# A change to a kernel

A Trainium2 kernel in raw Bass. Each change is traced through the code before it is run; then its result is given, and at the end why.

## The inputs

From the reference program:

~~~python
kernel_name = 'mk_perceiver_d2_seqx_r4_6d7c9e'
~~~

The reference program's inputs, by name, type and shape:

~~~text
x: float32 [1, 128, 256]
ctx_1024: float32 [1, 12544, 256]
mask_BxSxS2_ff1: float32 [1, 128, 12544]
L0_xattn_Wq: float32 [256, 256]
L0_xattn_bq: float32 [256]
L0_xattn_Wk: float32 [256, 256]
L0_xattn_bk: float32 [256]
L0_xattn_Wv: float32 [256, 256]
L0_xattn_bv: float32 [256]
L0_attn_ln1_w: float32 [256]
L0_attn_ln1_b: float32 [256]
L0_attn_q_w: float32 [64, 256]
L0_attn_q_b: float32 [64]
L0_attn_k_w: float32 [64, 256]
L0_attn_k_b: float32 [64]
L0_attn_v_w: float32 [256, 256]
L0_attn_v_b: float32 [256]
L0_attn_o_w: float32 [256, 256]
L0_attn_o_b: float32 [256]
L0_attn_ln2_w: float32 [256]
L0_attn_ln2_b: float32 [256]
L0_attn_f1_w: float32 [1024, 256]
L0_attn_f1_b: float32 [1024]
L0_attn_f2_w: float32 [256, 1024]
L0_attn_f2_b: float32 [256]
L0_ffn_w_gate: float32 [1024, 256]
L0_ffn_w_up: float32 [1024, 256]
L0_ffn_w_down: float32 [256, 1024]
L1_xattn_Wq: float32 [256, 256]
L1_xattn_bq: float32 [256]
L1_xattn_Wk: float32 [256, 256]
L1_xattn_bk: float32 [256]
L1_xattn_Wv: float32 [256, 256]
L1_xattn_bv: float32 [256]
L1_xattn_Wo: float32 [256, 256]
L1_xattn_bo: float32 [256]
L1_attn_time_decay: float32 [256]
L1_attn_time_first: float32 [256]
L1_attn_time_mix: float32 [256]
L1_attn_combined_mix: float32 [256]
L1_attn_Wk: float32 [256, 256]
L1_attn_Wv: float32 [256, 256]
L1_attn_Wr: float32 [256, 256]
L1_attn_Wo: float32 [256, 256]
L1_ffn_w1: float32 [1024, 256]
L1_ffn_conv_w: float32 [1024, 1, 3]
L1_ffn_conv_b: float32 [1024]
L1_ffn_w2: float32 [256, 1024]
~~~

## The kernel

This version passes the check below. Parts that the changes do not touch are left out, as marked.

~~~python
from contextlib import ExitStack
import concourse.bass as bass
from concourse import mybir
ALU = mybir.AluOpType
ACT = mybir.ActivationFunctionType
F32 = mybir.dt.float32
BF16 = mybir.dt.bfloat16
AX_X = mybir.AxisListType.X
P = 128
D = 256
DC = D // P
H = 16
HD = D // H
SK = 12544
TILES = 7
KB = TILES * P
NB = SK // KB
HALF = KB // 2
VW = 32
FF = 1024
FC = FF // P
FEAT = 64
QKV = 2 * FEAT + D
ROUND = 12582912.0
MASK_SCALE = 1e-4
# ... lines 26 to 29 left out
SPLIT = 3
SECOND_AT = 0
def perceiver(nc, a, out):
    with ExitStack() as ctx:
        def sb(name, shape, dt=F32):
            return ctx.enter_context(nc.sbuf_tensor(name, shape, dt))
        signals = {}
        def sig(name):
            if name not in signals:
                signals[name] = ctx.enter_context(nc.semaphore(name))
            return signals[name]
        ps_scores = ctx.enter_context(nc.psum_tensor("ps_scores", [P, 4, 512], F32))
        ps_max = ctx.enter_context(nc.psum_tensor("ps_max", [P, 2, 512], F32))
        ps_proj = ctx.enter_context(nc.psum_tensor("ps_proj", [P, 512], F32))
        ps_out = ctx.enter_context(nc.psum_tensor("ps_out", [P, 512], F32))
# ... lines 45 to 49 left out
        k_high = [sb(f"k_high{b}", [P, DC, KB], BF16) for b in range(2)]
        values = [sb(f"values{b}", [P, TILES, H, VW]) for b in range(2)]
        probs = sb("probs", [P, 4, 8 * P])
        q_pad = sb("q_pad", [P, DC, 2 * P])
        q_high = sb("q_high", [P, DC, 2, P], BF16)
        unread = sb("unread", [P, 2, HALF], BF16)
        tile_max = sb("tile_max", [P, H, 2])
# ... lines 57 to 62 left out
        acc = sb("acc", [P, H, HD + 1])
        rden = sb("rden", [P, H])
        ident = sb("ident", [P, P])
# ... lines 66 to 70 left out
        wk = [sb(f"wk{l}", [P, DC, D]) for l in range(2)]
        wv = [sb(f"wv{l}", [P, DC, D]) for l in range(2)]
# ... lines 73 to 79 stand in the diff
        stat = sb("stat", [P, 64])
# ... lines 81 to 87 stand in the diff
            at, got = 0, []
            for n in sizes:
                got.append(r[:, at:at + n])
                at += n
            assert at <= r.shape[1]
# ... lines 93 to 95 left out
        w_qkv, w_o, w_f1, w_f2, b_qkv, b_o, b_f2 = cut(room_w, [DC * QKV, DC * D, DC * FF, FC * D, QKV, D, D])
        w_qkv, w_o, w_f1, w_f2 = three(w_qkv), three(w_o), three(w_f1), three(w_f2, FC)
        w_kvro = cut(room_w, [4 * DC * D])[0].rearrange("p (w c n) -> p w c n", w=4, c=DC)
        qf, qz = cut(room_t, [D, 2 * D])
        a0, a1, z, feat, feat_e, feat_t, att, vone, tmp = cut(room_t, [D, D, QKV, P, P, DC * P, P, D + 2, D])
# ... lines 101 to 103 left out
        dd, ee = cut(masks, [4 * DC * P, 4 * DC * P])
        hp, hc, hs = [three(x, FC) for x in cut(masks, [FC * (P + 2), FC * P, FC * P])]
        hq, hqt = [x.bitcast(BF16) for x in cut(room_t, [FF // 2, FF // 2])]
        b_f1, conv_w, conv_b = small[:, 0:8], small[:, 8:32].rearrange("p (c w) -> p c w", c=FC), small[:, 32:40]
# ... lines 108 to 113 stand in the diff
        def w_stage(n):
            at = 2 * FF * n if n < 3 else 4 * DC * D + 2 * FF * (n - 3)
            return room_w[:, at:at + 2 * FF]
# ... lines 117 to 128 left out
        def is_split(m):
            return m in (NB, NB + 1)
# ... lines 131 to 154 left out
        def scores_in(T, half):
            if is_last(T // TILES) and T % TILES % 2 and half == 0:
                return ps_max[:, :, :]
            return ps_scores[:, 2 * half:2 * half + 2, :]
        def pair_bank(i):
            return (ps_scores[:, 0:2, :], ps_scores[:, 2:4, :], ps_max[:, :, :])[i % 3]
        def max_of(m, j):
            c, half, zz, g = j // 16, j // 8 % 2, j // 4 % 2, j % 4
# ... lines 163 to 168 stand in the diff
            return m < NB and (t == LAST_AT or m > 0 and t == SUMS_AT)
        def before_mask(m, t, count):
            return 0 if late_bank(m, t) else count if m == 0 or m >= NB else min(count, 1)
        LAST_AT, SUMS_AT, WEIGHTS_AT = 5, 1, 2
        def count_at(m, t):
            l, n = divmod(m, NB)
            own, now, ahead = (0, 0, 0), (0, 0, 0), (0, 0, 0)
            first, middle = SCORED_AT[l][t], WEIGHED_AT[l][t]
            if m == NB:
                own = (3, 3, 2) if t < SPLIT - 1 else own
                now = ((0, 0, 0), (0, 0, 0), (2, 2, 2), (2, 2, 2), (2, 2, 2), (2, 2, 2), (2, 0, 2))[t]
            elif m == NB + 1:
# ... lines 181 to 187 stand in the diff
                ahead = (0, 0, 2) if t == LAST_AT else (first, middle, 2) if t > LAST_AT else ahead
            return own, now, ahead
        MAXIMA, MAX_BANK, MAX_AFTER = {}, {}, {}
        for l in range(2):
            done = {NB * l: (2 * H, H)[l]}
            read = {bank: 2 * H * NB * l + (2 * H, H)[l] for bank in range(2)}
            turn_of = 0
            for m in range(NB * l, NB * (l + 1)):
                for t in range(TILES):
                    counts = count_at(m, t)
                    MAXIMA[m, t] = []
                    for k in range(3):
                        here = []
                        for to, count in zip((m, m + 1, m + 2), counts):
                            at = done.get(to, 0)
# ... lines 203 to 226 left out
        def max_bank(m, j):
            if m == 0:
                return (ps_max[:, j % 2, :], ps_scores[:, j % 2, :])[1 - j // 2 % 2]
            return (ps_max[:, 0, :], ps_max[:, 1, :], ps_proj)[MAX_BANK[m, j]]
# ... lines 231 to 252 left out
        def _(sp):
# ... lines 254 to 256 left out
            def row(dst, name, n, said):
                sp.dma_start(dst, a[name].rearrange("(o n) -> o n", o=1).to_broadcast([P, n])).then_inc(sig(said), 16)
# ... lines 259 to 293 left out
            for n in range(3):
                sp.dma_start(w_stage(n), a[W_NAMES[n]]).then_inc(sig(f"tern_loaded{n}"), 16)
# ... lines 296 to 298 left out
            for m in range(BLOCKS):
# ... lines 300 to 304 left out
                    load_ctx(m + 3)
                if m == 0:
# ... lines 307 to 316 stand in the diff
                    col(t_decay, "L1_attn_time_decay")
                    col(t_first, "L1_attn_time_first")
                    col(t_mix, "L1_attn_time_mix")
                    col(c_mix, "L1_attn_combined_mix")
                    sp.dma_start(wo[:, :, :], a["L1_xattn_Wo"]).then_inc(sig("consts"), 16)
                    row(bo[:, :], "L1_xattn_bo", D, "consts")
                if m == NB - 1:
                    sp.wait_ge(sig("tern_rounded"), 3 * 3 * PIECES)
                    for dst, name in ((w_qkv, "L0_attn_qkv_w"), (w_o, "L0_attn_o_w"), (w_f1, "L0_attn_f1_w"), (w_f2, "L0_attn_f2_w")):
                        sp.dma_start(dst, a[name]).then_inc(sig("mid_weights"), 16)
# ... lines 327 to 335 stand in the diff
                    for n in (3, 4):
                        sp.dma_start(w_stage(n), a[W_NAMES[n]]).then_inc(sig(f"tern_loaded{n}"), 16)
            sp.wait_ge(sig("result"), 1)
            sp.dma_start(out, xs[0][:, :]).then_inc(sig("stored"), 16)
            sp.wait_ge(sig("stored"), 16)
        @block.gpsimd
        def _(pool):
# ... lines 343 to 345 left out
            nc.gpsimd.memset(ident[:, :], 0.0).then_inc(sig("pool_fill"), 1)
# ... lines 347 to 362 left out
            def bias(m, part):
# ... lines 364 to 367 left out
            def ternary(i):
# ... lines 369 to 375 left out
                if step == 0:
                    ins = nc.gpsimd.tensor_scalar(w, w, w_scale[:, n:n + 1], -1.0, ALU.mult, ALU.max)
                elif step == 1:
                    ins = nc.gpsimd.tensor_scalar(w, w, 1.0, ROUND, ALU.min, ALU.add)
                else:
                    ins = nc.gpsimd.tensor_scalar(tern[n][:, cols], w, ROUND, None, ALU.subtract)
# ... lines 382 to 385 left out
                nc.gpsimd.tensor_copy(k_high[m % 2][:, c, :], k_full[m % 3][:, c, :]).then_inc(sig("k_high"), 1)
# ... lines 387 to 412 left out
            for m in range(BLOCKS):
# ... lines 414 to 418 left out
                for t in range(TILES):
# ... lines 420 to 431 left out
                    if l == 0 and n + 1 < NB and t in (4, 6):
                        bias(m + 1, t // 5)
                if n == NB - 1:
                    decay_sums(stage(m, TILES - 1))
# ... lines 436 to 441 stand in the diff
            pool.wait_ge(sig("mix_made"), 3)
# ... lines 443 to 458 left out
            for k in (0, 2):
                for c in range(len(CONV_SPLIT), FC):
# ... lines 461 to 463 left out
                    nc.gpsimd.tensor_tensor(hc[:, c, :], hc[:, c, :], xn[:, 0:P], ALU.add).then_inc(sig("pool_conv"), 1)
# ... lines 465 to 467 left out
        def _(act):
# ... lines 469 to 471 left out
            def ln_root(k):
                act.wait_ge(sig("ln_var"), k + 1 - int(k > 1))
                nc.scalar.activation(stat[:, 9:10], stat[:, 7:8], ACT.Sqrt, bias=ln_eps).then_inc(sig("ln_std"), 1)
            def ln_root_twice(k):
                act.wait_ge(sig("ln_var"), k + 1)
                nc.scalar.activation(stat[:, 31:32], stat[:, 7:8], ACT.Sqrt, bias=ln_eps2, scale=1.0 + LN_EPS).then_inc(sig("ln_std"), 1)
                nc.scalar.activation(stat[:, 9:10], stat[:, 7:8], ACT.Sqrt, bias=ln_eps).then_inc(sig("ln_std"), 1)
            def root_table():
                act.wait_ge(sig("ones_set"), 1)
                nc.scalar.activation(stat[:, 30:31], ones[:, 0:1], ACT.Sqrt).then_inc(sig("table_loaded"), 1)
# ... lines 482 to 487 stand in the diff
                nc.scalar.activation(tern[n][:, :], w_stage(n), ACT.Abs, accum_out=w_sum[:, n:n + 1]).then_inc(sig("abs_sums"), 1)
            def keys_out(m, j, bank=ps_proj):
# ... lines 490 to 495 left out
                nc.scalar.activation(k_full[m % 3][:, oc, cols], bank[:, 0:HALF], ACT.Identity,
                                     bias=bk[m // NB][:, oc:oc + 1]).then_inc(sig("k_copied"), 1)
            def values_out(m, u, bank=ps_proj):
                act.wait_ge(sig("v_ready"), PAIRS * m + u + 1)
                at = tiles_of(u)
                need("pv_done", TILES * (m - 2) + at.stop)
                nc.scalar.copy(values[m % 2][:, at, :, 0:HD],
                               bank[:, 0:D * (at.stop - at.start)].rearrange("p (t h d) -> p t h d", h=H, d=HD)).then_inc(sig("v_copied"), 1)
# ... lines 504 to 548 left out
            def between_out(*units):
                for u in units:
                    what, m, j = BETWEEN[u]
                    (keys_out if what == "k" else values_out)(m, j, between_bank(u))
            for l in range(2):
# ... lines 554 to 560 left out
                nc.scalar.activation(q_high[:, :, :, :].rearrange("p c z q -> p (c z q)"), ps_max[:, 1, :], ACT.Identity,
                                     scale=1.0 if l else MASK_SCALE).then_inc(sig("q_copied"), 1)
# ... lines 563 to 611 left out
                if l == 0:
                    root_table()
# ... lines 614 to 631 stand in the diff
                        nc.scalar.activation(three(gelu, FC)[:, c, :], ps_scores[:, c // 4, 128 * (c % 4):128 * (c % 4) + 128],
                                             ACT.Gelu, bias=b_f1[:, c:c + 1]).then_inc(sig("gelu_ready"), 1)
# ... lines 634 to 637 left out
                    nc.scalar.activation(stat[:, 30:31], ones[:, 0:1], ACT.Silu).then_inc(sig("table_loaded"), 1)
                    between_out(7, 8)
                    act.wait_ge(sig("xq_turned"), 1)
                    nc.scalar.copy(bigt.bitcast(BF16)[:, 0:D], ps_max[:, 0, :].bitcast(BF16)[:, 0:D]).then_inc(sig("xq_ready"), 1)
                    for half in range(2):
                        act.wait_ge(sig("gate_ready"), half + 1)
                        act.wait_ge(sig("scales_made"), 2)
                        nc.scalar.activation(gelu[:, 512 * half:512 * (half + 1)], ps_scores[:, half, :], ACT.Silu,
                                             scale=stat[:, 20:21]).then_inc(sig("silu_ready"), 1)
                    between_out(9, 10, 11)
# ... lines 648 to 654 stand in the diff
            act.wait_ge(sig("turned_copied"), 7)
            nc.scalar.activation(three(xm)[:, 1, :], three(rt)[:, 1, 1:P + 1], ACT.Identity, scale=t_mix[:, 1:2]).then_inc(sig("xm_begun"), 1)
# ... lines 657 to 659 left out
            nc.scalar.activation(num, ps_scores[:, 2, 0:D], ACT.Exp, scale=-1.0).then_inc(sig("r_exp"), 1)
# ... lines 661 to 665 left out
            nc.scalar.activation(stat[:, 30:31], ones[:, 0:1], ACT.Silu).then_inc(sig("table_loaded"), 1)
            act.wait_ge(sig("gq_turned"), 1)
            nc.scalar.copy(xn_t[:, :, :].rearrange("p c t -> p (c t)").bitcast(BF16)[:, 0:D], ps_max[:, 0, :].bitcast(BF16)[:, 0:D]).then_inc(sig("gq_ready"), 1)
            for c in CONV_SPLIT:
                act.wait_ge(sig("hidden_ready"), c // 4 + 1)
                nc.scalar.activation(hc[:, c, :], hp[:, c, 1:P + 1], ACT.Identity, scale=conv_w[:, c, 1:2],
                                     bias=conv_b[:, c:c + 1]).then_inc(sig("conv_first"), 1)
# ... lines 673 to 682 left out
        def _(dve):
            links = [0]
            def link(ins):
                links[0] += 1
                ins.then_inc(sig("dve_link"), 1)
                dve.wait_ge(sig("dve_link"), links[0])
            def note(ins):
                links[0] += 1
                ins.then_inc(sig("dve_link"), 1)
            def out_(ins, name, value=1):
                ins.then_inc(sig(name), 1)
                dve.wait_ge(sig(name), value)
# ... lines 695 to 698 left out
            def ln(k, src, dst, then):
                link(v.bn_stats(stat[:, 0:6], src))
                v.bn_aggr(stat[:, 6:8], stat[:, 0:6]).then_inc(sig("ln_var"), 1)
                dve.wait_ge(sig("ln_std"), k + 1)
                link(v.reciprocal(stat[:, 10:11], stat[:, 9:10]))
                ins = v.tensor_scalar(dst, src, stat[:, 6:7], stat[:, 10:11], ALU.subtract, ALU.mult)
                if then:
# ... lines 706 to 711 stand in the diff
                ins.then_inc(sig("ln_var"), 1)
                dve.wait_ge(sig("ln_var"), k)
# ... lines 714 to 727 stand in the diff
                link(v.tensor_scalar(big_tmp, src, stat[:, 15:16], ROUND, ALU.mult, ALU.add))
                return v.tensor_scalar(dst, big_tmp, ROUND + 127.0, ROUND, ALU.min, ALU.subtract)
            def quant_halves(src, dst, w, at, arrived, name):
# ... lines 731 to 733 left out
                dve.wait_ge(sig("dve_link"), links[0])
# ... lines 735 to 737 left out
                for half in range(2):
                    cols = slice(512 * half, 512 * (half + 1))
                    rounded(src(half), tmp_big(FF)[:, cols], dst[:, cols]).then_inc(sig(name), 1)
                note(v.tensor_scalar(stat[:, at:at + 1], stat[:, 13:14], 1.0 / 127.0, w_inv[:, w:w + 1], ALU.mult, ALU.mult))
                dve.wait_ge(sig("dve_link"), links[0])
            def tmp_big(width):
                return probs[:, 0, 0:width]
            def maximum(m, j):
                c, half, zz, g = max_of(m, j)
# ... lines 747 to 749 left out
                dve.wait_ge(sig("max_ready"), J + 1)
                if m < NB:
                    if j % 8 == 0 and j < 16:
                        dve.wait_ge(sig(f"mask_n_loaded{m % 2}"), m // 2 * 16 + 16)
                    need("max_free", J - 1)
# ... lines 755 to 761 stand in the diff
                if i == 0:
# ... lines 763 to 769 stand in the diff
                dve.wait_ge(sig("max_free"), 2 * H * of + (H if first else 2 * H))
                ins = v.tensor_reduce(block_max[:, :], tile_max[:, :, 0:1] if first else tile_max[:, :, :], AX_X, ALU.max)
                if m < NB:
                    link(ins)
                    ins = v.tensor_scalar(block_max[:, :], block_max[:, :], 1 / MASK_SCALE, -1 / MASK_SCALE, ALU.mult, ALU.add)
                ins.then_inc(c, 1)
# ... lines 776 to 787 left out
            def late_sums():
                for n in (3, 4):
                    dve.wait_ge(sig(f"tern_loaded{n}"), 16)
                    v.tensor_reduce(w_sum[:, n:n + 1], w_stage(n), AX_X, ALU.add, apply_absolute_value=True).then_inc(sig("late_sums"), 1)
# ... lines 792 to 826 left out
            hd = lambda t: t.rearrange("p (h d) -> p h d", h=H)
            for l in range(2):
# ... lines 829 to 841 stand in the diff
                if l == 0:
                    for j in range(2 * H):
                        maximum(0, j)
                else:
                    for i in range(H // 2):
                        pair_maximum(NB, i)
                chain(NB * l)
                for n in range(NB):
                    m = NB * l + n
                    for t in range(TILES):
# ... lines 852 to 859 left out
                        for k, j in behind_scores[early:]:
                            maximum(k, j)
# ... lines 862 to 869 stand in the diff
                            weight_scales(ps_proj[:, 0:2], slice(3, 5), "late_w_sums")
                            late_ternary(3)
# ... lines 872 to 883 left out
                            chain(chained(m, t))
# ... lines 885 to 891 stand in the diff
                    link(v.bn_stats(stat[:, 0:6], x1))
# ... lines 893 to 927 stand in the diff
                    link(v.tensor_tensor(x2, ps_proj[:, 0:D], tmp, ALU.add))
                    ln_quant(4, x2, bigq.bitcast(BF16)[:, 0:D], (0, 1), 20, "xq_made")
                    def gated(half):
                        cols = slice(512 * half, 512 * (half + 1))
                        dve.wait_ge(sig("gate_ready"), 3 + half)
                        dve.wait_ge(sig("silu_ready"), 1 + half)
                        link(v.scalar_tensor_tensor(out=big[:, cols], in0=ps_scores[:, 2 + half, :], scalar=stat[:, 21:22],
                                                    in1=gelu[:, cols], op0=ALU.mult, op1=ALU.mult))
                    quant_halves(lambda half: big[:, 512 * half:512 * (half + 1)], bigq.bitcast(BF16), 2, 22, gated, "hq_made")
# ... lines 937 to 945 stand in the diff
            v.memset(three(aa)[:, :, 0:1], 0.0).then_inc(sig("mix_made"), 1)
# ... lines 947 to 953 left out
            dve.wait_ge(sig("turned_copied"), 7)
            r3, xm3, kk3, uk3, pm3 = three(rt), three(xm), three(kk), three(uk), three(pmax)
            for c in range(DC):
                now, before, after = r3[:, c, 1:P + 1], r3[:, c, 0:P], r3[:, c, 2:P + 2]
# ... lines 958 to 962 left out
                ins = v.scalar_tensor_tensor(out=xm3[:, c, :], in0=(before, after)[c], scalar=c_mix[:, c:c + 1], in1=xm3[:, c, :],
                                             op0=ALU.mult, op1=ALU.add)
                ins.then_inc(sig("xm_ready"), 1)
# ... lines 966 to 1029 left out
        def _(pe):
            mm, tr = nc.tensor.matmul, nc.tensor.transpose
            def need(name, value):
                if value > 0:
                    pe.wait_ge(sig(name), value)
            def turn(src, dst):
# ... lines 1036 to 1041 stand in the diff
                return last
            def ctx_ready(m):
                pe.wait_ge(sig(f"ctx_loaded{m % 3}"), (m // 3 + int(m % 3 > 0)) * 16)
            def values_in(m, u, bank=ps_proj):
                l, at = m // NB, tiles_of(u)
# ... lines 1047 to 1055 left out
            def keys_in(m, j, bank=ps_proj):
# ... lines 1057 to 1063 left out
                for c in range(DC):
                    last = mm(bank[:, 0:HALF], wk[l][:, c, P * oc:P * (oc + 1)], ctx_t[m % 3][:, c, HALF * half:HALF * (half + 1)],
                              start=(c == 0), stop=(c == DC - 1))
                last.then_inc(sig("k_ready"), 1)
# ... lines 1068 to 1075 stand in the diff
                    pe.wait_ge(sig("first_high"), 1 + j // (H // 2))
                elif j % H == 0:
                    pe.wait_ge(sig("k_high"), 2 * m + j // H)
# ... lines 1079 to 1084 left out
                else:
                    pe.wait_ge(sig("max_free"), MAX_AFTER[m, j])
                product(m, j, max_bank(m, j))
            def pair_maximum(m, i):
                if i == 0:
                    pe.wait_ge(sig("k_high"), 2 * m + 1)
# ... lines 1091 to 1095 left out
            def scores(m, t):
# ... lines 1097 to 1120 left out
                for g in range(4):
                    rows = slice(32 * g, 32 * (g + 1))
                    mm(banks[g], minus16[rows, :], max_rows[stage(m, t) % 2][rows, :], start=True, stop=True)
                for c in range(DC):
                    for g in range(4):
                        rows = slice(32 * g, 32 * (g + 1))
# ... lines 1127 to 1199 left out
            def idle_products(n, bank=ps_out):
                for _ in range(n):
                    mm(bank[:, 0:D], ident[:, :], wq[0][:, 0, :], start=True, stop=True)
# ... lines 1203 to 1207 left out
            for l in range(2):
# ... lines 1209 to 1255 left out
                for n in range(NB):
                    m = NB * l + n
                    for t in range(TILES):
# ... lines 1259 to 1276 left out
                        if (m, t) == (0, WEIGHTS_AT):
                            pe.wait_ge(sig("abs_sums"), 3)
                            mm(lent(m, t)[:, 0:3], ones[:, :], w_sum[:, 0:3], start=True, stop=True).then_inc(sig("w_sums"), 1)
                        if m == BLOCKS - 1 and t == LATE_AT:
                            proj_free(("w_scaled", 2))
                            pe.wait_ge(sig("late_sums"), 2)
# ... lines 1283 to 1289 stand in the diff
                    idle_products(2, ps_proj)
                weigh(NB * l + NB - 1, TILES - 1)
# ... lines 1292 to 1295 left out
                if l == 1:
                    idle_products(1, ps_max[:, 1, :])
                if l == 0:
                    between_in(0, 1, 2)
                pe.wait_ge(sig("acc_added"), STAGES_OF[l][1])
# ... lines 1301 to 1308 stand in the diff
                    for n in range(2):
                        last = tr(ps_max[0:FEAT, 0, P * n:P * (n + 1)], feat[:, FEAT * n:FEAT * (n + 1)], ident[:, :])
                    last.then_inc(sig("feat_turned"), 1)
                    pe.wait_ge(sig("feat_t_ready"), 1)
                    mm(ps_proj[:, 0:P], feat_t[0:FEAT, P:2 * P], feat_t[0:FEAT, 0:P], start=True, stop=True).then_inc(sig("att_ready"), 1)
                    pe.wait_ge(sig("att_masked"), 1)
                    pe.wait_ge(sig("v_one"), 1)
                    mm(ps_proj[:, 0:D + 1], att, vone[:, 0:D + 1], start=True, stop=True).then_inc(sig("num_ready"), 1)
                    between_in(4)
# ... lines 1318 to 1328 stand in the diff
                                      start=(k == 0), stop=(k == DC - 1))
                        last.then_inc(sig("f1_ready"), 1)
# ... lines 1331 to 1351 left out
                    for half in range(2):
                        pe.wait_ge(sig("hq_made"), half + 1)
                        for c in range(4):
                            at = 512 * half + P * c
                            last = tr(hidden_bank(half)[:, P * c:P * (c + 1)], xq[:, at:at + P], ident16[:, :])
                        last.then_inc(sig("hq_turned"), 1)
                    for c in range(FC):
                        pe.wait_ge(sig("hq_ready"), c // 4 + 1)
                        last = mm(ps_proj[:, 0:D], bigt.bitcast(BF16)[:, P * c:P * (c + 1)], tern[2][:, D * c:D * (c + 1)],
                                  start=(c == 0), stop=(c == FC - 1))
                    last.then_inc(sig("down_ready"), 1)
# ... lines 1363 to 1370 stand in the diff
            turn(xn, ps_max[:, 1, :]).then_inc(sig("turned"), 1)
            idle_products(4)
# ... lines 1373 to 1384 left out
            mm(ps_proj[:, 0:D], three(num)[:, 1, :], w_kvro[:, 3, 1, :], start=False, stop=True).then_inc(sig("rwkv_ready"), 1)
# ... lines 1386 to 1390 left out
            pe.wait_ge(sig("scales_made"), 3)
            tr(ps_proj[:, 0:P], stat[:, 24:25].to_broadcast([P, P]), ident[:, :]).then_inc(sig("step_rows"), 1)
# ... lines 1393 to 1468 left out
~~~

## The check

Each version is built for the chip and then run in the instruction-level simulator with its race detector on. The run must end, and the outputs must be finite and agree with the reference within bounds. A version can fail by a data race, a semaphore race, a deadlock, NaN or inf, wrong values, a read of memory that it has not written, or a refusal by the build. The simulator fills memory that was never written with NaN and refuses most reads of bytes that still belong to an earlier tile.

## Change 1, to the kernel above

~~~diff
--- before.py
+++ after.py
@@ -73,7 +73,7 @@
         wo = sb("wo", [P, DC, D])
         bq = [sb(f"bq{l}", [P, D]) for l in range(2)]
         bk = [sb(f"bk{l}", [P, DC]) for l in range(2)]
-        bv = [sb(f"bv{l}", [P, D]) for l in range(2)]
+        bv = sb("bv", [P, D])
         bo = sb("bo", [P, D])
         tern = [sb(f"tern{n}", [P, 2 * FF], BF16) for n in range(5)]
         small = sb("small", [P, 96])
@@ -81,7 +81,6 @@
         xs = [sb(f"x{n}", [P, D]) for n in range(2)]
         xn = sb("xn", [P, D])
         xn_t = sb("xn_t", [P, DC, P])
-        lnw = sb("lnw", [P, 2, D])
         room_w = sb("room_w", [P, DC * QKV + DC * D + DC * FF + FC * D + QKV + 2 * D])
         room_t = sb("room_t", [P, 2600])
         def cut(r, sizes):
@@ -108,6 +107,7 @@
         t_decay, t_first, t_mix, c_mix = (small[:, 40 + 2 * n:42 + 2 * n] for n in range(4))
         one_mix, decay_t, first_t = (small[:, 48 + 2 * n:50 + 2 * n] for n in range(3))
         w_sum, w_mean, w_scale = small[:, 56:61], small[:, 61:66], small[:, 66:71]
+        ln1_w, ln1_b, ln2_w, ln2_b, bv_t = (small[:, 80 + 2 * n:82 + 2 * n] for n in range(5))
         w_inv, ln_eps, ln_eps2 = small[:, 71:76], small[:, 77:78], small[:, 78:79]
         step_row = probs[:, 2, 0:P]
         W_NAMES = ["L0_ffn_w_gate", "L0_ffn_w_up", "L0_ffn_w_down", "L1_ffn_w1", "L1_ffn_w2"]
@@ -163,6 +163,12 @@
             return (half, c, zz, g) if is_split(m) else (c, half, zz, g)
         SCORED_AT = ((2, 1, 2, 1, 2, 1, 1), (2, 2, 2, 2, 2, 2, 2))
         WEIGHED_AT = ((0, 2, 0, 2, 0, 2, 2), (0, 2, 0, 2, 0, 0, 0))
+        def max_keys(m, half):
+            cut = SPLIT * P if is_split(m) else HALF
+            return slice(cut, KB) if half else slice(0, cut)
+        def max_width(m, half):
+            keys = max_keys(m, half)
+            return slice(0, keys.stop - keys.start)
         def sums_turned_in(m, t):
             return in_stage(m, t) == SUMS_AT and stage(m, t) > STAGES_OF[m // NB][0]
         def late_bank(m, t):
@@ -181,7 +187,7 @@
                 own = (2, 2, 0) if t == 0 else own
                 now = ((0, 0, 2), (2, 2, 2), (2, 2, 2), (2, 2, 2), (2, 2, 2), (3, 3, 0), (0, 0, 0))[t]
             elif m == 0:
-                now = (2, 2, 2) if t < LAST_AT else (0, 2, 0) if t == LAST_AT else now
+                now = (1, 2, 2) if t == WEIGHTS_AT else (2, 2, 2) if t < LAST_AT else (1, 2, 0) if t == LAST_AT else now
             elif n + 1 < NB and t <= LAST_AT:
                 now = (first, middle, 2 if t < LAST_AT else 0)
             if n + 2 < NB and m != NB:
@@ -307,10 +313,11 @@
                     load_q_weights(1)
                     load_k_weights(1)
                     load_v_weights(1)
-                    row(bv[0][:, :], "L0_xattn_bv", D, "consts")
-                    row(bv[1][:, :], "L1_xattn_bv", D, "consts")
-                    row(lnw[:, 0, :], "L0_attn_ln1_w", D, "consts")
-                    row(lnw[:, 1, :], "L0_attn_ln1_b", D, "consts")
+                    row(bv[:, :], "L0_xattn_bv", D, "consts")
+                    for dst, name in ((ln1_w, "L0_attn_ln1_w"), (ln1_b, "L0_attn_ln1_b"), (ln2_w, "L0_attn_ln2_w"), (ln2_b, "L0_attn_ln2_b"),
+                                      (bv_t, "L1_xattn_bv")):
+                        for c in range(DC):
+                            sp.dma_start(dst[:, c:c + 1], a[name].rearrange("(c p o) -> c p o", c=DC, o=1)[c]).then_inc(sig("vectors"), 16)
                     col(b_f1, "L0_attn_f1_b")
                     col(conv_w, "L1_ffn_conv_w")
                     col(conv_b, "L1_ffn_conv_b")
@@ -327,9 +334,6 @@
                     for dst, at, n, name in ((b_qkv, 0, FEAT, "L0_attn_q_b"), (b_qkv, FEAT, FEAT, "L0_attn_k_b"),
                                              (b_qkv, 2 * FEAT, D, "L0_attn_v_b"), (b_o, 0, D, "L0_attn_o_b"), (b_f2, 0, D, "L0_attn_f2_b")):
                         row(dst[:, at:at + n], name, n, "mid_weights")
-                    sp.wait_ge(sig("ln1_applied"), 1)
-                    for n, name in enumerate(("L0_attn_ln2_w", "L0_attn_ln2_b")):
-                        row(lnw[:, n, :], name, D, "ln2_loaded")
                     sp.wait_ge(sig("mid_free"), 1)
                     for n, name in enumerate(("L1_attn_Wk", "L1_attn_Wv", "L1_attn_Wr", "L1_attn_Wo")):
                         sp.dma_start(w_kvro[:, n], a[name]).then_inc(sig("mid_weights"), 16)
@@ -436,6 +440,8 @@
                 if m == NB - 1:
                     for k in (NB, NB + 1):
                         for c in range(DC):
+                            if (k, c) == (NB, 0):
+                                pool.wait_ge(sig("ln1_applied"), 1)
                             if (k, c) == (NB + 1, 1):
                                 pool.wait_ge(sig("ln2_applied"), 1)
                             high(k, c)
@@ -482,6 +488,12 @@
             def turned(k, src, dst):
                 act.wait_ge(sig("turned"), k + 1)
                 nc.scalar.copy(dst, src).then_inc(sig("turned_copied"), 1)
+            def turned_scaled(k, w, b):
+                if k == 1:
+                    act.wait_ge(sig("vectors"), 16 * 5 * DC)
+                act.wait_ge(sig("turned"), k + 1)
+                nc.scalar.activation(xn_t[:, 1, :], ps_max[:, 0, P:2 * P], ACT.Identity, scale=w[:, 1:2] if w is not None else 1.0,
+                                     bias=b[:, 1:2]).then_inc(sig("turned_copied"), 1)
             def abs_sum(n):
                 act.wait_ge(sig(f"tern_loaded{n}"), 16)
                 act.wait_ge(sig("abs_sums"), n)
@@ -614,18 +626,18 @@
                     between_out(0)
                     ln_root_twice(1)
                     between_out(1)
-                    turned(1, ps_max[:, 0, 0:D], xn_t[:, :, :].rearrange("p c t -> p (c t)"))
+                    turned_scaled(1, ln1_w, ln1_b)
                     between_out(2)
                     act.wait_ge(sig("feat_min"), 1)
                     nc.scalar.activation(feat_e, feat_e, ACT.Exp).then_inc(sig("feat_exp"), 1)
-                    between_out(3)
                     act.wait_ge(sig("feat_turned"), 1)
                     nc.scalar.copy(feat_t[0:FEAT, :], ps_max[0:FEAT, 0, 0:D]).then_inc(sig("feat_t_ready"), 1)
+                    between_out(3)
                     turned(2, ps_max[:, 0, 0:D], xn_t[:, :, :].rearrange("p c t -> p (c t)"))
                     between_out(4)
                     ln_root(3)
                     between_out(5)
-                    turned(3, ps_max[:, 0, 0:D], xn_t[:, :, :].rearrange("p c t -> p (c t)"))
+                    turned_scaled(3, ln2_w, ln2_b)
                     between_out(6)
                     for c in range(FC):
                         act.wait_ge(sig("f1_ready"), 4 * (c // 4) + 4)
@@ -648,7 +660,7 @@
                     for half in range(2):
                         act.wait_ge(sig("hq_turned"), half + 1)
                         nc.scalar.copy(bigt.bitcast(BF16)[:, 512 * half:512 * (half + 1)], hidden_bank(half)).then_inc(sig("hq_ready"), 1)
-            turned(5, ps_max[:, 0, 0:D], xn_t[:, :, :].rearrange("p c t -> p (c t)"))
+            turned_scaled(5, None, bv_t)
             ln_root(6)
             act.wait_ge(sig("turned"), 7)
             nc.scalar.copy(three(rt)[:, :, 1:P + 1], ps_max[:, 1, 0:D].rearrange("p (c t) -> p c t", c=DC)).then_inc(sig("turned_copied"), 1)
@@ -706,6 +718,9 @@
                     out_(ins, then[0], then[1])
                 else:
                     link(ins)
+            def scaled(k, w, b):
+                dve.wait_ge(sig("turned"), k)
+                v.tensor_scalar(xn_t[:, 0, :], ps_scores[:, 3, 0:P], w[:, 0:1] if w is not None else 1.0, b[:, 0:1], ALU.mult, ALU.add).then_inc(sig("first_scaled"), 1)
             def ln_quant(k, src, dst, wn, at, name):
                 link(v.bn_stats(stat[:, 0:6], src))
                 ins = v.bn_aggr(stat[:, 6:8], stat[:, 0:6])
@@ -714,14 +729,15 @@
                 link(v.tensor_scalar(xn[:, :], src, stat[:, 6:7], None, ALU.subtract))
                 note(v.tensor_reduce(stat[:, 12:13], xn[:, :], AX_X, ALU.max, apply_absolute_value=True))
                 dve.wait_ge(sig("ln_std"), k + 1)
+                dve.wait_ge(sig("dve_link"), links[0])
+                link(v.tensor_scalar(stat[:, 13:14], stat[:, 9:10], 1e-5, stat[:, 12:13], ALU.mult, ALU.max))
+                link(v.reciprocal(stat[:, 14:15], stat[:, 13:14]))
+                link(v.tensor_scalar(stat[:, 15:16], stat[:, 14:15], 127.0, None, ALU.mult))
+                rounded(xn[:, :], tmp_big(D), dst).then_inc(sig(name), 1)
                 link(v.reciprocal(stat[:, 10:11], stat[:, 9:10]))
-                link(v.tensor_scalar(stat[:, 13:14], stat[:, 12:13], stat[:, 10:11], 1e-5, ALU.mult, ALU.max))
-                link(v.reciprocal(stat[:, 14:15], stat[:, 13:14]))
-                link(v.tensor_scalar(stat[:, 15:16], stat[:, 14:15], 127.0, stat[:, 10:11], ALU.mult, ALU.mult))
-                rounded(xn[:, :], tmp_big(D), dst).then_inc(sig(name), 1)
+                link(v.tensor_scalar(stat[:, 33:34], stat[:, 13:14], 1.0 / 127.0, stat[:, 10:11], ALU.mult, ALU.mult))
                 for n, w in enumerate(wn):
-                    v.tensor_scalar(stat[:, at + n:at + n + 1], stat[:, 13:14], 1.0 / 127.0, w_inv[:, w:w + 1],
-                                    ALU.mult, ALU.mult).then_inc(sig("scales_made"), 1)
+                    v.tensor_scalar(stat[:, at + n:at + n + 1], stat[:, 33:34], w_inv[:, w:w + 1], None, ALU.mult).then_inc(sig("scales_made"), 1)
                 dve.wait_ge(sig(name), 1)
                 dve.wait_ge(sig("scales_made"), (2, 3)[k > 4])
             def rounded(src, big_tmp, dst):
@@ -755,7 +771,7 @@
                     ins = v.tensor_tensor_reduce(unread[:, j % 2, :], max_bank(m, j)[:, 0:HALF], mask_n[m % 2][:, HALF * half:HALF * (half + 1)],
                                                  1.0, -3e38, ALU.add, ALU.max, tile_max[:, h, half:half + 1])
                 else:
-                    ins = v.tensor_reduce(tile_max[:, h, half:half + 1], max_bank(m, j)[:, 0:HALF], AX_X, ALU.max)
+                    ins = v.tensor_reduce(tile_max[:, h, half:half + 1], max_bank(m, j)[:, max_width(m, half)], AX_X, ALU.max)
                 ins.then_inc(sig("max_free"), 1)
             def pair_maximum(m, i):
                 c, half, zz, g = max_of(m, 2 * i)
@@ -763,7 +779,7 @@
                     need("max_chain", 2 * stage(m))
                 dve.wait_ge(sig("max_ready"), 2 * H * m + 2 * i + 2)
                 v.tensor_reduce(tile_max[:, :, half].rearrange("p (c g z) -> p c g z", c=DC, z=2)[:, c, g:g + 2, zz],
-                                pair_bank(i)[:, :, 0:HALF], AX_X, ALU.max).then_inc(sig("max_free"), 2)
+                                pair_bank(i)[:, :, max_width(m, half)], AX_X, ALU.max).then_inc(sig("max_free"), 2)
             def chain(m):
                 c = sig("max_chain")
                 of, first = block_of(m)
@@ -829,13 +845,20 @@
                 x_in = xs[l]
                 ln(5 * l, x_in[:, :], xn[:, :], ("xn_ready", l + 1))
                 link(v.memset(qz, 0.0))
-                dve.wait_ge(sig(f"q_bias{l}"), 16)
+                dve.wait_ge(sig(("q_bias0", "q_bias_scaled")[l]), (16, 1)[l])
                 dve.wait_ge(sig("q_ready"), l + 1)
-                link(v.tensor_tensor(qf, ps_proj[:, 0:D], bq[l][:, :], ALU.add))
+                if l == 0:
+                    link(v.tensor_tensor(qf, ps_proj[:, 0:D], bq[l][:, :], ALU.add))
                 qz5 = qz.rearrange("p (y e z d) -> p y e z d", y=2, z=2, d=HD)
                 for zz in range(2):
-                    v.tensor_scalar(qz5[:, zz, :, zz, :], qf.rearrange("p (e z d) -> p e z d", z=2, d=HD)[:, :, zz, :],
-                                    HD ** -0.5, None, ALU.mult).then_inc(sig("qz_ready"), 1)
+                    def of_half(x):
+                        return x.rearrange("p (e z d) -> p e z d", z=2, d=HD)[:, :, zz, :]
+                    if l == 0:
+                        ins = v.tensor_scalar(qz5[:, zz, :, zz, :], of_half(qf), HD ** -0.5, None, ALU.mult)
+                    else:
+                        ins = v.scalar_tensor_tensor(out=qz5[:, zz, :, zz, :], in0=of_half(ps_proj[:, 0:D]), scalar=HD ** -0.5,
+                                                     in1=of_half(bq[1][:, :]), op0=ALU.mult, op1=ALU.add)
+                    ins.then_inc(sig("qz_ready"), 1)
                 dve.wait_ge(sig("wide_filled"), 2)
                 v.memset(acc[:, :, :], 0.0)
                 link(v.memset(run_max(NB * l - 1), -1e30))
@@ -862,8 +885,11 @@
                         if sums_turned_in(m, t) and is_last(m):
                             add_sums(stage(m, t) - 1)
                         if (m, t) == (BIAS_AT, 2):
-                            dve.wait_ge(sig("consts"), 16 * 13)
-                            note(v.tensor_tensor(xs[0][:, :], xs[0][:, :], bv[0][:, :], ALU.add))
+                            dve.wait_ge(sig("consts"), 16 * 10)
+                            dve.wait_ge(sig("vectors"), 16 * 5 * DC)
+                            note(v.tensor_tensor(xs[0][:, :], xs[0][:, :], bv[:, :], ALU.add))
+                            dve.wait_ge(sig("q_bias1"), 16)
+                            v.tensor_scalar(bq[1][:, :], bq[1][:, :], HD ** -0.5, None, ALU.mult).then_inc(sig("q_bias_scaled"), 1)
                         if m == BLOCKS - 1 and t == SUMS_AT:
                             late_sums()
                         if m == BLOCKS - 1 and t == LATE_AT:
@@ -885,7 +911,11 @@
                 add_sums(STAGES_OF[l][1] - 1)
                 dve.wait_ge(sig("acc_added"), STAGES_OF[l][1])
                 link(v.reciprocal(rden[:, :], acc[:, :, HD]))
-                link(v.tensor_tensor(hd(probs[:, 1, 0:D]), acc[:, :, 0:HD], rden[:, :].unsqueeze(2).to_broadcast([P, H, HD]), ALU.mult))
+                ins = v.tensor_tensor(hd(xn[:, :] if l else probs[:, 1, 0:D]), acc[:, :, 0:HD], rden[:, :].unsqueeze(2).to_broadcast([P, H, HD]), ALU.mult)
+                if l == 1:
+                    out_(ins, "ov_ready")
+                else:
+                    link(ins)
                 if l == 0:
                     x1, x2 = xs[1][:, :], xs[0][:, :]
                     link(v.tensor_tensor(x1, probs[:, 1, 0:D], x_in[:, :], ALU.add))
@@ -893,35 +923,31 @@
                     v.bn_aggr(stat[:, 6:8], stat[:, 0:6]).then_inc(sig("ln_var"), 1)
                     dve.wait_ge(sig("ln_std"), 2)
                     link(v.reciprocal(stat[:, 32:33], stat[:, 31:32]))
-                    link(v.tensor_scalar(xn[:, :], x1, stat[:, 6:7], stat[:, 32:33], ALU.subtract, ALU.mult))
-                    dve.wait_ge(sig("consts"), 16 * 13)
-                    link(v.tensor_tensor(xn[:, :], xn[:, :], lnw[:, 0, :], ALU.mult))
-                    out_(v.tensor_tensor(xn[:, :], xn[:, :], lnw[:, 1, :], ALU.add), "ln1_applied")
+                    out_(v.tensor_scalar(xn[:, :], x1, stat[:, 6:7], stat[:, 32:33], ALU.subtract, ALU.mult), "ln1_applied")
+                    scaled(2, ln1_w, ln1_b)
                     dve.wait_ge(sig("ln_std"), 3)
                     link(v.reciprocal(stat[:, 10:11], stat[:, 9:10]))
                     link(v.tensor_scalar(a0, x1, stat[:, 6:7], stat[:, 10:11], ALU.subtract, ALU.mult))
                     dve.wait_ge(sig("mid_weights"), 16 * 9)
                     dve.wait_ge(sig("qkv_ready"), 1)
-                    link(v.tensor_tensor(z, ps_proj[:, 0:QKV], b_qkv, ALU.add))
+                    link(v.tensor_tensor(z[:, 0:P], ps_proj[:, 0:P], b_qkv[:, 0:P], ALU.add))
                     out_(v.tensor_scalar(feat_e, z[:, 0:P], 0.0, None, ALU.min), "feat_min")
                     v.memset(vone[:, D:D + 1], 1.0)
-                    v.tensor_copy(vone[:, 0:D], z[:, 2 * FEAT:QKV]).then_inc(sig("v_one"), 1)
+                    v.tensor_tensor(vone[:, 0:D], ps_proj[:, 2 * FEAT:QKV], b_qkv[:, 2 * FEAT:QKV], ALU.add).then_inc(sig("v_one"), 1)
                     dve.wait_ge(sig("feat_exp"), 1)
                     out_(v.scalar_tensor_tensor(out=feat, in0=z[:, 0:P], scalar=0.0, in1=feat_e, op0=ALU.max, op1=ALU.add), "feat_ready")
                     dve.wait_ge(sig("att_ready"), 1)
                     dve.wait_ge(sig("idents"), 3)
                     out_(v.tensor_tensor(att, ps_proj[:, 0:P], causal[:, :], ALU.mult), "att_masked")
                     dve.wait_ge(sig("num_ready"), 1)
-                    link(v.tensor_scalar(stat[:, 16:17], ps_proj[:, D:D + 1], 1e-6, None, ALU.add))
+                    v.tensor_copy(tmp, ps_proj[:, 0:D]).then_inc(sig("lin_ready"), 1)
+                    out_(v.tensor_scalar(stat[:, 16:17], ps_proj[:, D:D + 1], 1e-6, None, ALU.add), "den_read")
                     link(v.reciprocal(stat[:, 17:18], stat[:, 16:17]))
-                    out_(v.tensor_scalar(tmp, ps_proj[:, 0:D], stat[:, 17:18], None, ALU.mult), "lin_ready")
                     link(v.tensor_tensor(a1, a0, b_o, ALU.add))
                     dve.wait_ge(sig("o_ready"), 1)
-                    link(v.tensor_tensor(a1, ps_proj[:, 0:D], a1, ALU.add))
-                    ln(3, a1, xn[:, :], None)
-                    dve.wait_ge(sig("ln2_loaded"), 32)
-                    link(v.tensor_tensor(xn[:, :], xn[:, :], lnw[:, 0, :], ALU.mult))
-                    out_(v.tensor_tensor(xn[:, :], xn[:, :], lnw[:, 1, :], ALU.add), "ln2_applied")
+                    link(v.scalar_tensor_tensor(out=a1, in0=ps_proj[:, 0:D], scalar=stat[:, 17:18], in1=a1, op0=ALU.mult, op1=ALU.add))
+                    ln(3, a1, xn[:, :], ("ln2_applied", 1))
+                    scaled(4, ln2_w, ln2_b)
                     link(v.tensor_tensor(tmp, a1, b_f2, ALU.add))
                     link(v.tensor_tensor(tmp, tmp, x1, ALU.add))
                     dve.wait_ge(sig("f2_ready"), 1)
@@ -937,9 +963,10 @@
                     dve.wait_ge(sig("down_ready"), 1)
                     out_(v.scalar_tensor_tensor(out=xs[1][:, :], in0=ps_proj[:, 0:D], scalar=stat[:, 22:23], in1=x2,
                                                 op0=ALU.mult, op1=ALU.add), "mid_free")
-            out_(v.tensor_tensor(xn[:, :], probs[:, 1, 0:D], bv[1][:, :], ALU.add), "ov_ready")
             x4, x5, x6 = xs[0][:, :], xs[1][:, :], xs[0][:, :]
-            link(v.tensor_tensor(x4, xs[1][:, :], bo[:, :], ALU.add))
+            note(v.tensor_tensor(x4, xs[1][:, :], bo[:, :], ALU.add))
+            scaled(6, None, bv_t)
+            dve.wait_ge(sig("dve_link"), links[0])
             v.memset(three(rt)[:, :, 0:1], 0.0)
             v.memset(three(rt)[:, :, P + 1:P + 2], 0.0)
             v.memset(three(pmax)[:, :, 0:1], -1e38)
@@ -1036,6 +1063,10 @@
                 for c in range(DC):
                     last = tr(dst[:, P * c:P * (c + 1)], src[:, P * c:P * (c + 1)], ident[:, :])
                 return last
+            def turn_apart(src):
+                for c in range(DC):
+                    last = tr((ps_scores[:, 3, 0:P], ps_max[:, 0, P:2 * P])[c], src[:, P * c:P * (c + 1)], ident[:, :])
+                return last
             def project(dst, w, src=xn_t):
                 for c in range(DC):
                     last = mm(dst, src[:, c, :], w[:, c, :], start=(c == 0), stop=(c == DC - 1))
@@ -1068,8 +1099,7 @@
             def product(m, j, bank):
                 c, half, zz, g = max_of(m, j)
                 rows = slice(32 * g, 32 * (g + 1))
-                mm(bank[:, 0:HALF], q_high[rows, c, zz, :],
-                   k_high[m % 2][rows, c, HALF * half:HALF * (half + 1)], start=True, stop=True).then_inc(sig("max_ready"), 1)
+                mm(bank[:, max_width(m, half)], q_high[rows, c, zz, :], k_high[m % 2][rows, c, max_keys(m, half)], start=True, stop=True).then_inc(sig("max_ready"), 1)
             def maximum(m, j):
                 J = 2 * H * m + j
                 if m == 0 and j in (0, H // 2):
@@ -1283,7 +1313,7 @@
                             mm(ps_proj[:, 0:2], ones[:, :], w_sum[:, 3:5], start=True, stop=True).then_inc(sig("late_w_sums"), 1)
                         projections(m, t)
                         if (m, t) == (NB, 0):
-                            idle_products(3)
+                            idle_products(1)
                         for k, j in ahead:
                             maximum(k, j)
                 if l == 0:
@@ -1301,8 +1331,9 @@
                 if l == 0:
                     pe.wait_ge(sig("mid_weights"), 16 * 9)
                     pe.wait_ge(sig("ln1_applied"), 1)
-                    turn(xn, ps_max[:, 0, :]).then_inc(sig("turned"), 1)
+                    turn_apart(xn).then_inc(sig("turned"), 1)
                     pe.wait_ge(sig("turned_copied"), 2)
+                    pe.wait_ge(sig("first_scaled"), 1)
                     project(ps_proj[:, 0:QKV], w_qkv).then_inc(sig("qkv_ready"), 1)
                     between_in(3)
                     pe.wait_ge(sig("feat_ready"), 1)
@@ -1318,11 +1349,13 @@
                     pe.wait_ge(sig("lin_ready"), 1)
                     turn(tmp, ps_max[:, 0, :]).then_inc(sig("turned"), 1)
                     pe.wait_ge(sig("turned_copied"), 3)
+                    pe.wait_ge(sig("den_read"), 1)
                     project(ps_proj[:, 0:D], w_o).then_inc(sig("o_ready"), 1)
                     between_in(5, 6)
                     pe.wait_ge(sig("ln2_applied"), 1)
-                    turn(xn, ps_max[:, 0, :]).then_inc(sig("turned"), 1)
+                    turn_apart(xn).then_inc(sig("turned"), 1)
                     pe.wait_ge(sig("turned_copied"), 4)
+                    pe.wait_ge(sig("first_scaled"), 2)
                     for c in range(FC):
                         for k in range(DC):
                             last = mm(ps_scores[:, c // 4, P * (c % 4):P * (c % 4 + 1)], w_f1[:, k, P * c:P * (c + 1)], xn_t[:, k, :],
@@ -1363,8 +1396,9 @@
                     between_in(12)
             idle_products(1)
             pe.wait_ge(sig("ov_ready"), 1)
-            turn(xn, ps_max[:, 0, :]).then_inc(sig("turned"), 1)
+            turn_apart(xn).then_inc(sig("turned"), 1)
             pe.wait_ge(sig("turned_copied"), 6)
+            pe.wait_ge(sig("first_scaled"), 3)
             project(ps_proj[:, 0:D], wo).then_inc(sig("wo_ready"), 1)
             idle_products(3)
             pe.wait_ge(sig("rn_ready"), 1)
~~~

### Trace

1. The hunks, in order.
 - `bv` becomes one tile and `lnw` goes. Five [P,2] vectors take `small[:, 80:90]`.
 - `max_keys`/`max_width` are added, and block 0's `count_at` changes.
 - SP: ten column DMAs on `vectors`; the two ln2 row loads and the SP wait on `ln1_applied` go.
 - Pool: a wait on `ln1_applied` before `high(NB, 0)`.
 - ACT: `turned_scaled` for k = 1, 3, 5; `between_out(3)` moves later.
 - DVE: `scaled`; `ln_quant` reordered with `stat[:, 33]`; max widths; the q bias; the bias step; the layer tail; the attention middle; the ending.
 - PE: `turn_apart` into `ps_scores` bank 3 and `ps_max` bank 0; `product` widths; waits on `first_scaled` and `den_read`; fewer idle products.

2. Space in `small`. It is 96 wide. The last new slice is n = 4, columns 88:90. The old slices end at 79 (`ln_eps2` is 78:79), so nothing overlaps. Dropping `lnw` and one `bv` only frees bytes.

3. `consts` count. Before: four rows, three `col`, four `col`, `wo`, `bo` = 13. After: one row plus seven plus two = 10, and `16 * 10` waits for exactly that. `vectors`: 5 names x 2 chunks x 16 = 160, and both waits use `16 * 5 * DC` = 160. Each wait needs the full total, so no partial count can satisfy it. `bo` and `wo` fall under the ten.

4. Meaning of the vectors. `"(c p o) -> c p o"[c]` gives a [P,1] view with element c*128+p, put in column c. After the transpose, features lie on partitions, so scale and bias per partition are right. DVE takes column 0 for chunk 0 and ACT column 1 for chunk 1. Both waited for `vectors` first: DVE at (BIAS_AT, 2), ACT at k = 1.

5. `turned` numbering. `turned_scaled(1)` waits 2 and `scaled(2)` waits 2; then 4 and 4; then 6 and 6. The turns are q, ln1, linear, ln2, q, ov, rn, so 2, 4 and 6 are the `turn_apart` ones. `first_scaled` reaches 1, 2, 3, as PE waits. The last transpose carries the increment, and the Trainium skill's TensorE page says matmuls complete in program order, so bank 3 is written as well.

6. Can bank 3 be overwritten while DVE reads it? PE only waits between `turn_apart` and `first_scaled`. The f1 products go to banks 0 and 1. Earlier exponentials from bank 3 fed `weigh`, which PE issued and for whose sums it then waited (`acc_added`). The bank chosen by `between_bank` is left out; unit 2 is still unread by ACT when `turn_apart` runs, so this point rests on unseen lines.

7. Can writes of `xn_t` clash? `scaled(2)` follows `q_ready` on DVE; `scaled(4)` follows `o_ready`, which follows the PE reads of `turned(2)`'s copy; `scaled(6)` follows layer 1's `q_ready`. ACT writes chunk 1 after a `turned` value that PE raises after its earlier project. PE waits for both halves before each project. Closed.

8. Attention middle. `vone` now reads `ps_proj[:, 128:384]` directly. Could PE write `att` into the same bank meanwhile? `att` needs `feat_t_ready`, which needs `feat_ready`, raised by a DVE op issued after the `vone` op. The Vector page describes each op draining before the next starts, and the memory page calls the queue strict FIFO, so the read is over. `z` is read only in 0:128, which is what is written.

9. Deferred denominator. `tmp` gets the raw numerator; `den_read` is raised after column D is read; PE waits `den_read` before `project(ps_proj[:, 0:D], w_o)`. Rows are tokens, so `ps_proj * stat[:, 17:18] + a1` equals the old product divided per row. `stat[:, 17]` and `a1` are linked. The write of `tmp` for `b_f2` comes after `o_ready`, hence after its transposition. Only `in0` is in PSUM, which is legal.

10. `ln_quant`. Old: s13 = max(amax/std, 1e-5). New: max(1e-5*std, amax), and `stat[:, 33]` = s13/127/std. The quantised factor 127/s13 equals the old one and the output scale is the same. The noted `stat[:, 12]` is awaited through `dve_link` before use; `stat[:, 9]` through `ln_std`; 33 is linked before its readers. `scales_made` still rises once per entry of `wn`.

11. q bias. `q_bias_scaled` is incremented once by the in-place scale, after `q_bias1` >= 16. Layer 1 computes ps*s + b*s, equal to (ps+b)*s. Shapes: `qz5[:, zz, :, zz, :]` and `of_half` are both [P,8,16]. Does `ps_proj` stay valid for the second half? It is now read by both trips, and the last raises `qz_ready` to 4. PE's lines there are left out; the second trip would be exposed only if PE rewrote `ps_proj` after 3.

12. Maxima. For m = 14 and 15, half 0 has 384 keys and half 1 has 512. 512 fp32 fills one 2 KiB bank exactly. PE's write and DVE's reduce use the same `max_width`. Three tiles before `SPLIT` need exactly 384 keys, so the first chain covers them. Unsplit blocks keep 448, so the masked branch with `HALF` agrees.

13. `count_at` for m = 0. The old sum for block 1: 5 x 6 + 2 = 32. New: four trips of 6, 5 at t = 2, 3 at t = 5 = 32 = 2H. PE and DVE both take `MAXIMA` from the same table; the bank plan is left out.

14. Deadlock. Pool waits `ln1_applied`, which DVE raises after `ln_std` 2, itself from `ln_root_twice`; neither printed line needs `high(NB)`. ACT now copies `feat_t` before `between_out(3)`; PE issues `between_in(3)` before the feature transposes, and `feat_turned` needs only `feat_ready`. DVE's `scaled(2)` waits for PE's turn, which needs only `ln1_applied`, `mid_weights` and earlier steps. `ln_std` reaches 4 for `ln(3)`. SP's removed wait leaves `mid_free` as the guard for `room_w`.

15. Ending. `xn` is written in layer 1 after `q_ready`, hence after its previous transposition, and `ov_ready` is raised once. `x4` is noted and awaited by `dve_link` before later use. Adding `bv_t` to chunk features before `wo` matches the old sum.

16. Weighing. No printed line gives a fault. The riskiest new access is the bank 3 transpose, closed by `pe.wait_ge(sig("first_scaled"), ...)` on the reading side, with the banks of the between units unseen. The next risk is the double read of `ps_proj` for q. The forecast is a pass.

Verdict before the run: it passes the check (chance of passing: 80 in 100).

### Result

The version passed the check. It also gave the right result on a Trainium2 chip.

## Why change 1 passed

A near version failed with a data race:

~~~text
PsumBankConflict: PSUM bank conflict (core 0): Activation READ(ps_max) and the earlier DVE READ(ps_max) both use PSUM bank 4, partitions 0-31, and nothing orders them: the earlier instruction is DVE instruction #1084 and engine Activation is only synchronized with DVE instructions through #1083.
[cut]
~~~

From that version to this one:

~~~diff
--- before.py
+++ after.py
@@ -721,5 +721,5 @@
             def scaled(k, w, b):
                 dve.wait_ge(sig("turned"), k)
-                v.tensor_scalar(xn_t[:, 0, :], ps_max[:, 0, 0:P], w[:, 0:1] if w is not None else 1.0, b[:, 0:1], ALU.mult, ALU.add).then_inc(sig("first_scaled"), 1)
+                v.tensor_scalar(xn_t[:, 0, :], ps_scores[:, 3, 0:P], w[:, 0:1] if w is not None else 1.0, b[:, 0:1], ALU.mult, ALU.add).then_inc(sig("first_scaled"), 1)
             def ln_quant(k, src, dst, wn, at, name):
                 link(v.bn_stats(stat[:, 0:6], src))
@@ -1064,4 +1064,8 @@
                     last = tr(dst[:, P * c:P * (c + 1)], src[:, P * c:P * (c + 1)], ident[:, :])
                 return last
+            def turn_apart(src):
+                for c in range(DC):
+                    last = tr((ps_scores[:, 3, 0:P], ps_max[:, 0, P:2 * P])[c], src[:, P * c:P * (c + 1)], ident[:, :])
+                return last
             def project(dst, w, src=xn_t):
                 for c in range(DC):
@@ -1328,5 +1332,5 @@
                     pe.wait_ge(sig("mid_weights"), 16 * 9)
                     pe.wait_ge(sig("ln1_applied"), 1)
-                    turn(xn, ps_max[:, 0, :]).then_inc(sig("turned"), 1)
+                    turn_apart(xn).then_inc(sig("turned"), 1)
                     pe.wait_ge(sig("turned_copied"), 2)
                     pe.wait_ge(sig("first_scaled"), 1)
@@ -1350,5 +1354,5 @@
                     between_in(5, 6)
                     pe.wait_ge(sig("ln2_applied"), 1)
-                    turn(xn, ps_max[:, 0, :]).then_inc(sig("turned"), 1)
+                    turn_apart(xn).then_inc(sig("turned"), 1)
                     pe.wait_ge(sig("turned_copied"), 4)
                     pe.wait_ge(sig("first_scaled"), 2)
@@ -1393,5 +1397,5 @@
             idle_products(1)
             pe.wait_ge(sig("ov_ready"), 1)
-            turn(xn, ps_max[:, 0, :]).then_inc(sig("turned"), 1)
+            turn_apart(xn).then_inc(sig("turned"), 1)
             pe.wait_ge(sig("turned_copied"), 6)
             pe.wait_ge(sig("first_scaled"), 3)
~~~

The riskiest new access is the split evacuation of one transpose. DVE scales chunk 0 in `scaled` while ACT scales chunk 1 in `turned_scaled`. Both wait for `turned` (ACT at k = 1 also for `vectors`) and neither waits for the other, so nothing orders one read against the other.

The line that keeps this safe is `tr((ps_scores[:, 3, 0:P], ps_max[:, 0, P:2 * P])[c], ...)`, with `scaled` reading `ps_scores[:, 3, 0:P]`. The chunks lie in different PSUM banks.

The near version transposed both chunks into `ps_max[:, 0, :]`. DVE read columns `0:P` and ACT read `P:2 * P` of that bank. Its message names exactly this: an Activation read and an earlier DVE read of `ps_max`, both in bank 4, ACT synchronized with DVE only through #1083 while the read is #1084. `ps_scores` has four banks, so bank 4 is likely the first of `ps_max`. Which of the three call sites is meant is not named; likely the first, after `ln1_applied`.

The deciding rule is in the Trainium skill's PSUM page: two engines may not use one bank and quadrant at once, two reads and disjoint columns included. The message applies it to two reads. PE's waits on `turned_copied` and `first_scaled` then hold back its project until both copies have landed.

The trace in hindsight. The forecast was right. Step 6 came closest: it took up bank 3, but asked only about overwriting. No step asked whether the DVE read and the ACT read share a bank, which is what the near version got wrong, so the pass was reached without closing that risk.

Step 8 is false in "each op draining before the next starts": the Vector page adds that "A next op that is not held starts earlier".

The counts in steps 3, 12 and 13 recompute: 13 and 10, 160, 384 and 512, 32 and 32.

Steps 6, 11 and 13 rested on left-out lines: `between_bank`, PE's use of `qz_ready`, the bank plan. The pass settles those doubts for the simulated run.

To carry over. When a change splits the evacuation of one PSUM result between ScalarE and VectorE, check that the two reads lie in different banks (or quadrants) or are ordered by a semaphore; disjoint columns are not enough.
